# A change to a kernel

A Trainium2 kernel in raw Bass. Each change is traced through the code before it is run; then its result is given, and at the end why.

## The inputs

From the reference program:

~~~python
kernel_name = 'mk_conv_preact_d2_conv_nchw256_r2_909901'
_drawn_inputs = setup_inputs
def setup_inputs(seed: int=0):
    np.random.seed(seed)
    _w = jnp.asarray
    def _rec_inputs():
        import jax
        import jax.numpy as jnp
        _gk = jax.random.key(seed)
        x = -0.000125 + 0.9999 * jax.random.normal(jax.random.fold_in(_gk, 1), (2, 128, 128, 128), jnp.float32)
        return x
    x = _rec_inputs()
    def _L0_conv_setup():
        import jax, jax.numpy as jnp
        import numpy as np
        DIM = 128
        NUM_HEADS = 16
        WS = 8
        key = jax.random.key(seed)
        ks = jax.random.split(key, 6)
        B, C, H, W = (2, DIM, 128, 128)
        std = 1.0 / np.sqrt(C)
        x = jax.random.normal(ks[0], (B, C, H, W), dtype=jnp.float32)
        ac_w = jax.random.normal(ks[1], (C,), dtype=jnp.float32) * std
        ac_b = jax.random.normal(ks[2], (C,), dtype=jnp.float32) * 0.01
        qkv_w = jax.random.normal(ks[3], (3 * C, C), dtype=jnp.float32) * std
        proj_w = jax.random.normal(ks[4], (C, C), dtype=jnp.float32) * std
        proj_b = jax.random.normal(ks[5], (C,), dtype=jnp.float32) * 0.01
        return {'x': x, 'ac_w': ac_w, 'ac_b': ac_b, 'qkv_w': qkv_w, 'proj_w': proj_w, 'proj_b': proj_b}
    _L0_conv_all = _L0_conv_setup()
    _L0_conv_in = {k: v for k, v in _L0_conv_all.items() if k in ('ac_w', 'ac_b', 'qkv_w', 'proj_w', 'proj_b')}
    del _L0_conv_all
    def _L1_conv_setup():
        import jax, jax.numpy as jnp
        import numpy as np
        key = jax.random.key(seed)
        k1, k2, k3 = jax.random.split(key, 3)
        B, C, H, Wd = (16, 128, 56, 56)
        inp = jax.random.normal(k1, (B, C, H, Wd), dtype=jnp.float32)
        W = jax.random.normal(k2, (C, C, 3, 3), dtype=jnp.float32) / np.sqrt(C * 9)
        bias = jax.random.uniform(k3, (C, 1, 1), dtype=jnp.float32)
        return {'inp': inp, 'W': W, 'bias': bias}
    _L1_conv_all = _L1_conv_setup()
    _L1_conv_in = {k: v for k, v in _L1_conv_all.items() if k in ('W', 'bias')}
    del _L1_conv_all
    return {'x': x, 'L0_conv_ac_w': _L0_conv_in['ac_w'], 'L0_conv_ac_b': _L0_conv_in['ac_b'], 'L0_conv_qkv_w': _L0_conv_in['qkv_w'], 'L0_conv_proj_w': _L0_conv_in['proj_w'], 'L0_conv_proj_b': _L0_conv_in['proj_b'], 'L1_conv_W': _L1_conv_in['W'], 'L1_conv_bias': _L1_conv_in['bias']}
def setup_inputs(seed=0):
    import zlib
    import numpy as np
    out = dict(_drawn_inputs(seed))
    spreads = {}
    factors = {'L0_conv_ac_b': 40.345, 'L0_conv_proj_b': 5.661}
    for name, (base, spread) in spreads.items():
        noise = np.random.default_rng([zlib.crc32(name.encode()), seed]).standard_normal(out[name].shape)
        drawn = base * np.exp(spread * noise) if base else spread * noise
        out[name] = jnp.asarray(drawn.astype(out[name].dtype))
    for name, factor in factors.items():
        out[name] = (out[name] * factor).astype(out[name].dtype)
    return out
~~~

## The kernel

This version passes the check below. Parts that the changes do not touch are left out, as marked.

~~~python
from contextlib import ExitStack
import concourse.bass as bass
from concourse import mybir
F32 = mybir.dt.float32
F16 = mybir.dt.float16
ALU = mybir.AluOpType
ACT = mybir.ActivationFunctionType
AX = mybir.AxisListType
P = 128
BATCH = 2
C = 128
SIDE = 128
PIX = SIDE * SIDE
HEADS, HD, WS = 16, 8, 8
WIN = WS * WS
GROUPS, GC = 32, 4
EPS = 1e-5
UW = 8
UT = UW * WIN
UCOL = UW * WS
ACROSS = SIDE // UCOL
UNITS = PIX // UT
HG, HJ = 4, 4
PAIRS = UW // 2
PARTS = 3
ROWS = HJ * HD * PARTS
MROWS = 2 * HJ
HP = HEADS // 2
VC = 4 * HD
BUFS = 3
G_MAX = 6.0
PAIR_MAX = 4096.0
# ... lines 33 to 35 left out
CROWS = 8
CUNITS = SIDE // CROWS
HALO = CROWS + 2
WIDE = SIDE + 2
TAPS = 9
CHUNK = 4
AHEAD = 4
# ... lines 43 to 48 stand in the diff
            return ctx.enter_context(nc.sbuf_tensor(name, shape, dt))
        img = sb("img", [P, SIDE, SIDE])
        q_stack = sb("q_stack", [P, BUFS, HG, UT], F16)
        k_stack = sb("k_stack", [P, BUFS, HG, HJ, UT], F16)
        v_ext = sb("v_ext", [P, BUFS, UW, HP, VC])
# ... lines 54 to 60 left out
        ident = sb("ident", [P, P])
        share = sb("share", [P, P])
        ones = sb("ones", [2, P])
        vecs = sb("vecs", [P, 4])
        st = sb("st", [P, UNITS, 6])
        sc = sb("sc", [P, 24])
        cf = sb("cf", [P, 12])
# ... lines 68 to 76 stand in the diff
        probs = part(1024, 2 * 512).rearrange("p (s t) -> p s t", s=2)
# ... lines 78 to 88 stand in the diff
        c_out = [part(4096 + i * 1024, 1024).rearrange("p (r c) -> p r c", r=CROWS) for i in range(2)]
        raw_qkv = part(0, 384).rearrange("p (t c) -> p t c", t=3)
        raw_proj = part(384, 256).rearrange("p (a c r) -> p a c r", a=2, c=4)
        raw_conv = part(640, C * TAPS).rearrange("p (i k) -> p i k", k=TAPS)
        ps = ctx.enter_context(nc.psum_tensor("ps", [P, 8, 512], F32))
        S_B, ST_B, PV_B, GA, GB = 0, 2, 4, 6, 7
        m4 = sb("m4", [P, HJ])
        names = {}
        def sem(name, per=1):
            s = ctx.enter_context(nc.semaphore(name))
            names[name] = (s, per)
            return s
        aff_done = sem("aff_done"); gpre_done = sem("gpre_done"); g32_done = sem("g32_done")
        g_hi_done = sem("g_hi_done", 2); g_lo_done = sem("g_lo_done", 2)
        q_done = sem("q_done"); k_done = sem("k_done"); v_done = sem("v_done", 2)
# ... lines 104 to 150 stand in the diff
            with eng.Fori(0, (CUNITS - 4) // 2) as t:
                one(t * 2 + 1, 1, False, False)
                one(t * 2 + 2, 0, False, False)
            for t in range(CUNITS - 3, CUNITS):
                one(t, t % 2, False, t == CUNITS - 1)
        def key_major(row, by_window=False):
            if by_window:
                return row.rearrange("p (w k) -> p k w", w=UW)
            return row.rearrange("p (k w) -> p k w", w=UW)
        def peeled(i, k):
            return isinstance(i, int) and i == k
        def before_last(t):
            return 1 if peeled(t, CUNITS - 2) else 0
        def v_heads(bank, parity):
# ... lines 165 to 171 stand in the diff
            sp.dma_start(raw_qkv, qkv_w.rearrange("(t d) c -> d t c", t=3)).then_inc(w_in, 16)
            for a in range(2):
                sp.dma_start(raw_proj[:, a, :, 0:2 * HD], proj_w[:, a * 64:(a + 1) * 64].rearrange("o (c r) -> o c r", r=16)).then_inc(w_in, 16)
            sp.dma_start(raw_conv, conv_w.rearrange("o i h w -> o i (h w)")).then_inc(w_in, 16)
            for i, v in enumerate((ac_w, ac_b, proj_b)):
                sp.dma_start(vecs[:, i:i + 1], v.rearrange("(c a) -> c a", a=1)).then_inc(w_in, 16)
# ... lines 178 to 183 stand in the diff
                    if "B" in on:
                        d, mb = n + 2, (m + 2) % BUFS
                        after(sp, stack_in, d - 1)
                        for s in (q_lo_done, q_hi_done, k_hi_done, k_lo_done):
                            after(sp, s, d)
                        both = stackd[mb].rearrange("a r s t -> r a s t")
                        sp.dma_start(both[:, :, 0:2, :], qk[:, :, :].rearrange("p (a s) t -> p a s t", s=2)).then_inc(qk_sent, 16)
                        sp.dma_start(both[:, :, 2, :], qk[:, 1:3, :]).then_inc(qk_sent, 16)
                        after(sp, qk_sent, d)
# ... lines 193 to 198 stand in the diff
                            sp.dma_start(k_stack[n_r * j:n_r * j + n_r, mb, :, j, :], k_rows[j]).then_inc(stack_in, 16)
                    if "C" in on:
                        d, mb = n + 1, (m + 1) % BUFS
                        after(sp, m_in, d - 1)
                        after(sp, m_hi_done, d)
                        after(sp, m_lo_done, d)
                        sp.dma_start(maxd[mb], m_pair[:, :, :]).then_inc(m_sent, 16)
                        after(sp, m_sent, d)
                        after(sp, st_done, d - BUFS)
                        sp.dma_start(q_stack[ROWS:ROWS + MROWS, mb, :, :].rearrange("r g (p t) -> r (g p) t", p=PAIRS),
                                     maxd[mb].rearrange("(a j) s t -> (j s) a t", j=HJ)).then_inc(m_in, 16)
                iterations(sp, b, one)
                def conv_one(t, par, top, bottom):
                    n = t + b * CUNITS
                    row = t * CROWS
# ... lines 214 to 229 left out
        def _(pool):
# ... lines 231 to 243 left out
            g.affine_select(out=ident[:, :], in_=ident[:, :], compare_op=ALU.not_equal, fill=1.0,
                            base=0, pattern=[[-1, P]], channel_multiplier=1).then_inc(pool_set, 1)
            pool.wait_ge(pool_set, 7)
            sv = share[:, :].rearrange("p (a c) -> p a c", c=GC)
            g.affine_select(out=sv, in_=sv, compare_op=ALU.is_ge, fill=0.0,
                            base=0, pattern=[[-GC, GROUPS], [0, GC]], channel_multiplier=1).then_inc(pool_set, 1)
            pool.wait_ge(pool_set, 8)
            mv = m4[ROWS:P, :]
            g.affine_select(out=mv, in_=mv, compare_op=ALU.is_ge, fill=0.0,
                            base=0, pattern=[[-2, HJ]], channel_multiplier=1).then_inc(pool_set, 1)
            pool.wait_ge(pool_set, 9)
            g.affine_select(out=sv, in_=sv, compare_op=ALU.is_ge, fill=0.0,
                            base=GC - 1, pattern=[[GC, GROUPS], [0, GC]], channel_multiplier=-1).then_inc(pool_set, 1)
            pool.wait_ge(pool_set, 10)
            g.affine_select(out=mv, in_=mv, compare_op=ALU.is_ge, fill=0.0,
                            base=1, pattern=[[2, HJ]], channel_multiplier=-1).then_inc(pool_set, 1)
            pool.wait_ge(pool_set, 11)
            g.memset(k_stack[:, :, :, :, :].bitcast(F32), 0.0).then_inc(pool_set, 1)
# ... lines 262 to 287 stand in the diff
                    after(pool, cev_done, n)
                    g.tensor_tensor(c_out[par][:, :, :], c_out[par][:, :, :],
                                    img[:, bass.ds(t * CROWS, CROWS), :], ALU.add).then_inc(cadd_done, 1)
                conv_units(pool, b, conv_one)
        @block.scalar
        def _(act):
            a = nc.scalar
            for n in COUNTED:
                s, per = names[n]
                act.sem_inc(s, AHEAD * per)
# ... lines 298 to 300 left out
            act.wait_ge(pe_step, 3)
            a.copy(w_hi[:, :, :], ps[:, 0, 0:3 * P].rearrange("p (t d) -> p t d", t=3)).then_inc(act_step, 1)
            act.wait_ge(pe_step, 4)
            a.copy(pw[:, :, :], ps[:, 1, 0:2 * P].rearrange("p (t d) -> p t d", t=2)).then_inc(act_step, 1)
            for j in range(3):
                k0, k1 = 4 * j, min(4 * j + 4, TAPS)
                act.wait_ge(pe_step, 5 + j)
# ... lines 308 to 313 stand in the diff
                        after(act, st_done, n, w + 1)
# ... lines 315 to 347 stand in the diff
                            act.wait_ge(coef_ready, 2 * b + 1)
# ... lines 349 to 369 stand in the diff
                    n = t + b * CUNITS
                    def high(t, n, par, r0, r1):
                        after(act, conv_done, n - 2)
                        a.activation(cx_hi[par][:, r0:r1, 1:1 + SIDE], img[:, bass.ds(t * CROWS - 1 + r0, r1 - r0), :],
                                     ACT.Identity, scale=cf[:, C_SLOPE:C_SLOPE + 1], bias=cf[:, C_OFF:C_OFF + 1]).then_inc(chi_done, 1)
                    if top:
                        act.wait_ge(coef_ready, 2 * b + 2)
# ... lines 377 to 379 left out
                    for c in range(2):
                        after(act, conv_done, n, c + 1)
                        after(act, out_done, n - 2)
                        a.activation(c_out[par][:, CHUNK * c:CHUNK * c + CHUNK, :],
                                     ps[:, 2 * par + c, :].rearrange("p (r c) -> p r c", r=CHUNK), ACT.Identity,
                                     scale=ws[:, R_CONV:R_CONV + 1], bias=vecs[:, 3:4]).then_inc(cev_done, 1)
                conv_units(act, b, conv_one)
        @block.vector
        def _(dve):
            v = nc.vector
            chain = [0]
            def link(ins):
                chain[0] += 1
                ins.then_inc(dve_step, 1)
                dve.wait_ge(dve_step, chain[0])
            dve.wait_ge(w_in, 16 * 8)
            v.tensor_reduce(am[:, 0:1], raw_qkv, AX.XY, ALU.max, apply_absolute_value=True).then_inc(amax_done, 1)
            v.tensor_reduce(am[:, 1:2], raw_conv, AX.XY, ALU.max, apply_absolute_value=True).then_inc(amax_done, 1)
            dve.wait_ge(pe_step, 1)
            link(v.tensor_reduce(am[0:2, 2:3], ps[0:2, 0, 0:P], AX.X, ALU.max))
            dve.wait_ge(pool_set, 7)
            v.tensor_scalar(am[0:2, 4:6], ident[0:2, 0:2], am[0:2, 2:3], None, ALU.mult).then_inc(diag_done, 1)
            dve.wait_ge(pe_step, 2)
            link(v.tensor_scalar(am[:, 6:8], ps[:, 0, 0:2], TINY, None, ALU.max))
            link(v.reciprocal(ws[:, 6:8], am[:, 6:8]))
            for col, src, f in ((S_QKV, ws[:, 6:7], QKV_SCALE), (S_CONV, ws[:, 7:8], CONV_SCALE),
                                (R_QKV, am[:, 6:7], 1.0 / QKV_SCALE), (R_CONV, am[:, 7:8], 1.0 / CONV_SCALE)):
# ... lines 407 to 412 stand in the diff
            for i in range(UNITS):
                dve.wait_ge(x_in[i // 8], 16)
                last = v.bn_stats(st[:, i, :], flat[:, i * UT:(i + 1) * UT])
            link(last)
            def norm(k):
# ... lines 418 to 420 left out
                v.bn_aggr(sc[:, 0:2], st[:, :, :].rearrange("p u s -> p (u s)")).then_inc(aggr_done, 1)
# ... lines 422 to 425 left out
                v.tensor_tensor(dev, t1, var, ALU.add).then_inc(dev_done, 1)
                dve.wait_ge(gvar_done, k + 1)
                v.tensor_scalar(gv, ps[:, GA, 1:2], EPS, None, ALU.add).then_inc(var_done, 1)
# ... lines 429 to 436 left out
            for c in range(3):
                if c == 0:
                    dve.wait_ge(act_step, 1)
                    link(v.tensor_tensor(w_lo[:, :, :], ps[:, 0, 0:3 * P].rearrange("p (t d) -> p t d", t=3), w_hi[:, :, :], ALU.subtract))
                k0, k1 = 4 * c, min(4 * c + 4, TAPS)
# ... lines 442 to 448 stand in the diff
            for b in range(BATCH):
                gm, r, t0, t1 = norm(2 * b)
                link(v.tensor_tensor(t0, r, vecs[:, 0:1], ALU.mult))
                link(v.tensor_tensor(t1, t0, gm, ALU.mult))
                link(v.tensor_tensor(sc[:, 9:10], vecs[:, 1:2], t1, ALU.subtract))
                link(v.tensor_tensor(cf[:, A_SLOPE:A_SLOPE + 1], t0, r, ALU.mult))
                link(v.tensor_tensor(cf[:, A_OFF:A_OFF + 1], sc[:, 9:10], r, ALU.mult))
                v.tensor_copy(cf[:, A_MEAN:A_MEAN + 1], gm).then_inc(coef_ready, 1)
# ... lines 457 to 474 stand in the diff
                            if p == 0 and h == 0:
                                after(dve, mt_done, n)
                            v.tensor_reduce(m_all[:, 0, 2 * h:2 * h + 2, p, :],
                                            ps[:, S_B + h, :].rearrange("p (g j k) -> p g j k", g=2, k=WIN), AX.X,
                                            ALU.max).then_inc(max_done, 1)
# ... lines 480 to 500 stand in the diff
                        after(dve, g32_done, n + 2)
                        v.scalar_tensor_tensor(out=gpre.rearrange("p (r c) -> p r c", r=WS),
                                               in0=img[:, bass.ds(row, WS), bass.ds(col, UCOL)],
# ... lines 504 to 524 stand in the diff
                gm, r, t0, t1 = norm(2 * b + 1)
                link(v.tensor_copy(cf[:, C_SLOPE:C_SLOPE + 1], r))
                link(v.tensor_tensor(t0, gm, r, ALU.mult))
                v.tensor_scalar(cf[:, C_OFF:C_OFF + 1], t0, -1.0, None, ALU.mult).then_inc(coef_ready, 1)
                dve.wait_ge(coef_ready, 2 * b + 2)
                for buf in cx_hi + cx_lo:
                    v.memset(buf[:, :, 0:WIDE:WIDE - 1], 0.0).then_inc(pads_zero, 1)
                for buf in (cx_hi[0], cx_lo[0]):
                    v.memset(buf[:, 0, 1:1 + SIDE], 0.0).then_inc(pads_zero, 1)
                def conv_one(t, par, top, bottom):
                    n = t + b * CUNITS
                    def low(t, n, par, r0, r1):
                        rows = cx32[:, r0:r1, :]
                        after(dve, clo_done, n - 1)
                        v.tensor_scalar(rows, img[:, bass.ds(t * CROWS - 1 + r0, r1 - r0), :],
                                        cf[:, C_SLOPE:C_SLOPE + 1], cf[:, C_OFF:C_OFF + 1], ALU.mult, ALU.add).then_inc(cx_done, 1)
# ... lines 541 to 566 left out
        def _(pe):
            t_ = nc.tensor
# ... lines 569 to 594 left out
            for b in range(BATCH):
                norm(2 * b)
                def one(i, m, on):
                    n = i + b * UNITS
                    def project(which, bank, event):
                        mb = (m + 2) % BUFS
                        three(ps[:, bank, :], w_hi[:, which, :], w_lo[:, which, :],
                              g_hi[:, mb, :, 0, :], g_lo[:, mb, :, 0, :]).then_inc(event, 1)
                    def v_rows(h):
                        mb = (m + 2) % BUFS
                        bank = GA + h
                        if h == 0:
                            after(pe, q_lo_done, n + 2)
                        else:
                            after(pe, k_lo_done, n + 2)
                        for w in range(4 * h, 4 * h + 4):
                            twice = [g[:, mb, w, :, :].rearrange("p e q -> p (e q)") for g in (g_hi, g_lo)]
# ... lines 612 to 619 stand in the diff
                            after(pe, max_done, n + 1, 2 * p + h - 1)
                            for gg in range(2):
                                for w in range(2):
# ... lines 623 to 630 stand in the diff
                        after(pe, exp_done, n, w - 1)
# ... lines 632 to 639 stand in the diff
                        if w % 4 == 0:
                            after(pe, o_done, n - 1, w // 4 + 1)
                        for hp in range(HP):
                            a, c = hp // 4, hp % 4
                            col = (w % 4) * P + a * WIN
                            mm = t_.matmul(ps[32 * c:32 * c + 32, PV_B + w // 4, col:col + WIN],
                                           v_ext[:, m, w, hp, :], probs[:, w % 2, hp * WIN:(hp + 1) * WIN],
                                           start=True, stop=True)
                        mm.then_inc(pv_done, 1)
                    def output(d):
                        after(pe, o_done, d)
                        for a in range(2):
                            mm = t_.matmul(ps[:, GB, :], pw[:, a, :], o_n[:, :, a, :], start=(a == 0), stop=(a == 1))
                        mm.then_inc(proj_done, 1)
                    if "B" in on:
# ... lines 655 to 690 stand in the diff
                    n = t + b * CUNITS
                    after(pe, chi_done, n)
                    after(pe, clo_done, n)
                    if top:
                        pe.wait_ge(pads_zero, 8 * b + 6)
                    if bottom:
                        pe.wait_ge(pads_zero, 8 * b + 8)
                    for c in range(2):
                        after(pe, cev_done, n - 2, c + 1)
                        for k in range(TAPS):
                            rows = slice(CHUNK * c + k // 3, CHUNK * c + k // 3 + CHUNK)
                            cols = slice(k % 3, k % 3 + SIDE)
                            mm = three(ps[:, 2 * par + c, :], c_hi[:, k, :], c_lo[:, k, :],
                                       cx_hi[par][:, rows, cols], cx_lo[par][:, rows, cols],
                                       first=(k == 0), last=(k == TAPS - 1))
# ... lines 706 to 726 left out
~~~

## The check

Each version is built for the chip and then run in the instruction-level simulator with its race detector on. The run must end, and the outputs must be finite and agree with the reference within bounds. A version can fail by a data race, a semaphore race, a deadlock, NaN or inf, wrong values, a read of memory that it has not written, or a refusal by the build. The simulator fills memory that was never written with NaN and refuses most reads of bytes that still belong to an earlier tile.

## Change 1, to the kernel above

~~~diff
--- before.py
+++ after.py
@@ -43,6 +43,7 @@
 def build(nc, x, ac_w, ac_b, qkv_w, proj_w, proj_b, conv_w, conv_b, out):
     stackd = nc.dram_tensor("stack_scratch", [BUFS, 2, P, PARTS, UT], F16, kind="Internal").ap()
     maxd = nc.dram_tensor("max_scratch", [BUFS, PAIRS * HEADS, 2, P], F16, kind="Internal").ap()
+    zerod = nc.dram_tensor("zero_scratch", [MROWS, HG, UT], F16, kind="Internal").ap()
     ctx = ExitStack()
     with ctx:
         def sb(name, shape, dt=F32):
@@ -68,9 +69,8 @@
         am = sb("am", [P, 8])
         ws = sb("ws", [P, 8])
         m_all = sb("m_all", [P, 2, HG, PAIRS, HJ])
-        tick = sb("tick", [P, 1])
         m_pair = sb("m_pair", [PAIRS * HEADS, 2, P], F16)
-        work = sb("work", [P, 6912])
+        work = sb("work", [P, 6656])
         def part(at, n):
             return work[:, at:at + n]
         qk = part(0, 1024).bitcast(F16).rearrange("p (s t) -> p s t", s=4)
@@ -78,11 +78,11 @@
         aff = part(2048, 512)
         gpre = part(2560, 512)
         g32 = part(3072, 512)
-        rden = part(3584, 512)
-        rsh = part(4096, 512)
+        sums = part(3584, 512)
+        guess = part(4096, 512)
+        recip = part(6144, 512)
         o_n = part(4608, 1024).rearrange("p (w a q) -> p w a q", w=UW, a=2)
         res = part(5632, 512)
-        n16 = HALO * WIDE
         cx_hi = [part(i * 652, 650).bitcast(F16).rearrange("p (r c) -> p r c", r=HALO) for i in range(2)]
         cx_lo = [part(1304 + i * 652, 650).bitcast(F16).rearrange("p (r c) -> p r c", r=HALO) for i in range(2)]
         cx32 = part(2608, HALO * SIDE).rearrange("p (r c) -> p r c", r=HALO)
@@ -104,47 +104,50 @@
         q_hi_done = sem("q_hi_done"); q_lo_done = sem("q_lo_done")
         k_hi_done = sem("k_hi_done"); k_lo_done = sem("k_lo_done")
         v_even_done = sem("v_even_done", 2); v_odd_done = sem("v_odd_done", 2)
-        qk_sent = sem("qk_sent", 32); stack_in = sem("stack_in", 80)
+        qk_sent = sem("qk_sent", 32); stack_in = sem("stack_in", 96)
         s_done = sem("s_done", 8); max_done = sem("max_done", 8)
         mt_done = sem("mt_done"); m_hi_done = sem("m_hi_done"); m_lo_done = sem("m_lo_done")
         m_sent = sem("m_sent", 16); m_in = sem("m_in", 16)
         st_done = sem("st_done", 8); exp_done = sem("exp_done", 8); pv_done = sem("pv_done", 8)
-        rden_done = sem("rden_done", 2); rsh_done = sem("rsh_done", 2); o_done = sem("o_done", 2)
+        sums_done = sem("sums_done", 2); ln_done = sem("ln_done", 2); guess_done = sem("guess_done", 2)
+        near_done = sem("near_done", 2); recip_done = sem("recip_done", 2); o_done = sem("o_done", 2)
         proj_done = sem("proj_done"); res_done = sem("res_done"); x1_done = sem("x1_done")
         bn_done = sem("bn_done")
         chi_done = sem("chi_done"); cx_done = sem("cx_done"); clo_done = sem("clo_done")
         conv_done = sem("conv_done", 2); cev_done = sem("cev_done", 2); cadd_done = sem("cadd_done")
         out_done = sem("out_done", 16); next_in = sem("next_in", 16); nbn_done = sem("nbn_done")
         settled = sem("settled")
-        w_in = sem("w_in"); x_in = [sem(f"x_in{i}") for i in range(4)]
+        zeros_out = sem("zeros_out"); w_in = sem("w_in"); x_in = [sem(f"x_in{i}") for i in range(4)]
         pool_set = sem("pool_set"); pe_step = sem("pe_step"); act_step = sem("act_step")
         dve_step = sem("dve_step"); coef_ready = sem("coef_ready"); pads_zero = sem("pads_zero")
         aggr_done = sem("aggr_done"); gmean_done = sem("gmean_done"); dev_done = sem("dev_done")
         gvar_done = sem("gvar_done"); var_done = sem("var_done"); root_done = sem("root_done")
         amax_done = sem("amax_done"); diag_done = sem("diag_done"); scaled_done = sem("scaled_done")
         COUNTED = [n for n in names if n not in (
-            "settled w_in x_in0 x_in1 x_in2 x_in3 pool_set pe_step act_step dve_step coef_ready pads_zero "
+            "settled zeros_out w_in x_in0 x_in1 x_in2 x_in3 pool_set pe_step act_step dve_step coef_ready pads_zero "
             "amax_done diag_done scaled_done aggr_done gmean_done dev_done gvar_done var_done root_done".split())]
         def after(eng, s, unit, k=None):
             name = next(n for n, (h, _) in names.items() if h is s)
             per = names[name][1]
             eng.wait_ge(s, unit * per + (AHEAD * per + (per if k is None else k)))
             if eng is nc.sync:
-                eng.sem_inc(settled, 1)
+                settle(eng)
+        def settle(eng):
+            eng.sem_inc(settled, 1)
         def pixels(u):
             return (u // ACROSS) * WS, (u % ACROSS) * UCOL
         block = ctx.enter_context(nc.Block())
         def iterations(eng, b, one):
             def active(i):
-                return {s for s, lead in (("G", 3), ("B", 2), ("C", 1), ("D", 0), ("R", -1))
+                return {s for s, lead in (("G", 3), ("B", 2), ("C", 1), ("D", 0), ("R", -1), ("X", -2))
                         if 0 <= i + lead < UNITS}
-            first, turns = 1, (UNITS - 4) // BUFS
+            first, turns = 2, (UNITS - 5) // BUFS
             for i in range(-3, first):
                 one(i, i % BUFS, active(i))
             with eng.Fori(0, turns) as t:
                 for k in range(BUFS):
                     one(t * BUFS + (first + k), (first + k) % BUFS, active(first))
-            for i in range(first + turns * BUFS, UNITS + 1):
+            for i in range(first + turns * BUFS, UNITS + 2):
                 one(i, i % BUFS, active(i))
         def conv_units(eng, b, one):
             one(0, 0, True, False)
@@ -165,7 +168,7 @@
             rows = slice(64 * parity, 64 * parity + 64)
             return ps[rows, bank, :].rearrange("p (w h e d) -> p w h e d", w=4, e=2, d=HD)[:, :, :, parity, :]
         A_SLOPE, A_OFF, A_MEAN, C_SLOPE, C_OFF = 0, 1, 2, 3, 4
-        S_QKV, S_CONV, R_QKV, R_CONV, R_EXP = 0, 1, 2, 3, 4
+        S_QKV, S_CONV, R_QKV, R_CONV, R_EXP, R_RES = 0, 1, 2, 3, 4, 5
         @block.sync
         def _(sp):
             sp.wait_ge(pool_set, 1)
@@ -178,6 +181,9 @@
             sp.dma_start(vecs[:, 3:4], conv_b.rearrange("c a b -> c (a b)")).then_inc(w_in, 16)
             for i in range(4):
                 sp.dma_start(img[:, 32 * i:32 * i + 32, :], x[0, :, 32 * i:32 * i + 32, :]).then_inc(x_in[i], 16)
+            sp.wait_ge(pool_set, 12)
+            sp.dma_start(zerod, k_stack[0:MROWS, 0, :, 0, :]).then_inc(zeros_out, 16)
+            sp.wait_ge(zeros_out, 16)
             for b in range(BATCH):
                 def one(i, m, on):
                     n = i + b * UNITS
@@ -193,6 +199,7 @@
                         after(sp, st_done, d - BUFS)
                         sp.dma_start(q_stack[0:ROWS, mb, :, :],
                                      stackd[mb, 0].rearrange("(g r) s t -> (r s) g t", g=HG)).then_inc(stack_in, 16)
+                        sp.dma_start(q_stack[ROWS:ROWS + MROWS, mb, :, :], zerod).then_inc(stack_in, 16)
                         k_rows = stackd[mb, 1].rearrange("(g j d) s t -> j (d s) g t", g=HG, j=HJ)
                         for j in range(HJ):
                             n_r = HD * PARTS
@@ -262,26 +269,35 @@
             pool.wait_ge(pool_set, 12)
             g.memset(v_ext[:, :, :, :, :], 0.0).then_inc(pool_set, 1)
             pool.wait_ge(pool_set, 13)
+            g.memset(q_stack[ROWS:P, :, :, :], 0.0).then_inc(pool_set, 1)
+            pool.wait_ge(pool_set, 14)
             ve = v_ext[:, :, :, :, :].rearrange("p m w h v -> p (m w h) v")
             g.memset(ve[0:64, :, 2 * HD:3 * HD], 1.0).then_inc(pool_set, 1)
-            pool.wait_ge(pool_set, 14)
+            pool.wait_ge(pool_set, 15)
             g.memset(ve[64:P, :, 3 * HD:4 * HD], 1.0).then_inc(pool_set, 1)
-            pool.wait_ge(pool_set, 15)
+            pool.wait_ge(pool_set, 16)
             for b in range(BATCH):
                 def one(i, m, on):
                     n = i + b * UNITS
+                    def nearness(d, h):
+                        after(pool, guess_done, d, h + 1)
+                        after(pool, o_done, d, h)
+                        g.tensor_tensor(recip, sums, guess, ALU.mult).then_inc(near_done, 1)
+                    if "X" in on:
+                        row, col = pixels(i - 2)
+                        here = img[:, bass.ds(row, WS), bass.ds(col, UCOL)]
+                        after(pool, res_done, n - 2)
+                        g.tensor_tensor(here, here, res.rearrange("p (r c) -> p r c", r=WS), ALU.add).then_inc(x1_done, 1)
                     if "R" in on:
-                        d = n - 1
-                        row, col = pixels(i - 1)
-                        here = img[:, bass.ds(row, WS), bass.ds(col, UCOL)]
-                        after(pool, res_done, d)
-                        g.tensor_tensor(here, here, res.rearrange("p (r c) -> p r c", r=WS), ALU.add).then_inc(x1_done, 1)
+                        nearness(n - 1, 1)
                     if "G" in on:
                         d, mb = n + 3, m % BUFS
                         after(pool, g_hi_done, d)
                         for e in range(2):
                             g.tensor_tensor(g_lo[:, mb, :, e, :], g32.rearrange("p (w q) -> p w q", w=UW),
                                             g_hi[:, mb, :, e, :], ALU.subtract).then_inc(g_lo_done, 1)
+                    if "D" in on:
+                        nearness(n, 0)
                 iterations(pool, b, one)
                 def conv_one(t, par, top, bottom):
                     n = t + b * CUNITS
@@ -308,6 +324,7 @@
                 a.copy(c_hi[:, k0:k1, :], ps[:, 2 + j, 0:(k1 - k0) * P].rearrange("p (t d) -> p t d", t=k1 - k0)).then_inc(act_step, 1)
             for b in range(BATCH):
                 root(2 * b)
+                act.preload_act_table_set("natural_log_exp_and_others")
                 def one(i, m, on):
                     n = i + b * UNITS
                     def exps(w):
@@ -315,33 +332,17 @@
                         after(act, pv_done, n, w - 1)
                         a.activation(probs[:, w % 2, :], ps[:, ST_B + w % 2, :], ACT.Exp,
                                      scale=ws[:, R_EXP:R_EXP + 1]).then_inc(exp_done, 1)
-                    if "B" in on:
-                        after(act, q_done, n + 2)
-                        after(act, qk_sent, n + 1)
-                        a.copy(qk[:, 1, :], ps[:, GA, :]).then_inc(q_hi_done, 1)
-                        after(act, k_done, n + 2)
-                        a.copy(key_major(qk[:, 2, :]), key_major(ps[:, GB, :], True)).then_inc(k_hi_done, 1)
-                    if "D" in on:
-                        exps(0)
-                    for h in range(2):
-                        if "B" in on:
-                            mb = (m + 2) % BUFS
-                            after(act, v_done, n + 2, h + 1)
-                            after(act, pv_done, n + 2 - BUFS)
-                            a.copy(v_ext[0:64, mb, 4 * h:4 * h + 4, :, 0:HD],
-                                   v_heads(GA + h, 0)).then_inc(v_even_done, 1)
-                        if "D" in on:
-                            exps(1 + h)
-                    if "D" in on:
-                        exps(3)
-                    if "R" in on:
-                        after(act, proj_done, n - 1)
-                        after(act, x1_done, n - 2)
-                        a.activation(res.rearrange("p (y n x) -> p n y x", y=WS, n=UW),
-                                     ps[:, GB, :].rearrange("p (n y x) -> p n y x", y=WS, n=UW), ACT.Identity,
-                                     scale=ws[:, R_QKV:R_QKV + 1], bias=vecs[:, 2:3]).then_inc(res_done, 1)
-                    if "D" in on:
-                        exps(4)
+                    def guesses(d, h):
+                        after(act, sums_done, d, h + 1)
+                        a.activation(guess, sums, ACT.Ln).then_inc(ln_done, 1)
+                        after(act, ln_done, d, h + 1)
+                        a.activation(guess, guess, ACT.Exp, scale=-1.0).then_inc(guess_done, 1)
+                    def v_even(h):
+                        mb = (m + 2) % BUFS
+                        after(act, v_done, n + 2, h + 1)
+                        after(act, pv_done, n + 2 - BUFS)
+                        a.copy(v_ext[0:64, mb, 4 * h:4 * h + 4, :, 0:HD],
+                               v_heads(GA + h, 0)).then_inc(v_even_done, 1)
                     if "G" in on:
                         row, col = pixels(i + 3)
                         if peeled(i, -3):
@@ -349,21 +350,47 @@
                         after(act, gpre_done, n + 2)
                         a.activation(aff.rearrange("p (r c) -> p r c", r=WS), img[:, bass.ds(row, WS), bass.ds(col, UCOL)],
                                      ACT.Identity, scale=cf[:, A_SLOPE:A_SLOPE + 1], bias=cf[:, A_OFF:A_OFF + 1]).then_inc(aff_done, 1)
-                    if "D" in on:
-                        exps(5)
-                    if "C" in on:
-                        after(act, mt_done, n + 1)
-                        after(act, m_sent, n)
-                        a.mul(m_pair[:, 0, :], ps[0:PAIRS * HEADS, GA, 0:P], 1.0 / PAIR_MAX).then_inc(m_hi_done, 1)
-                    if "D" in on:
-                        exps(6)
+                    if "B" in on:
+                        after(act, q_done, n + 2)
+                        after(act, qk_sent, n + 1)
+                        a.copy(qk[:, 1, :], ps[:, GA, :]).then_inc(q_hi_done, 1)
+                        after(act, k_done, n + 2)
+                        a.copy(key_major(qk[:, 2, :]), key_major(ps[:, GB, :], True)).then_inc(k_hi_done, 1)
+                    if "R" in on:
+                        guesses(n - 1, 1)
+                    if "D" in on:
+                        exps(0)
+                    if "B" in on:
+                        v_even(0)
+                    if "D" in on:
+                        exps(1)
                     if "G" in on:
                         after(act, g32_done, n + 3)
                         after(act, v_done, n)
                         for e in range(2):
                             a.copy(g_hi[:, m % BUFS, :, e, :], g32.rearrange("p (w q) -> p w q", w=UW)).then_inc(g_hi_done, 1)
                     if "D" in on:
+                        exps(2)
+                    if "B" in on:
+                        v_even(1)
+                    if "D" in on:
+                        for w in (3, 4, 5):
+                            exps(w)
+                    if "C" in on:
+                        after(act, mt_done, n + 1)
+                        after(act, m_sent, n)
+                        a.mul(m_pair[:, 0, :], ps[0:PAIRS * HEADS, GA, 0:P], 1.0 / PAIR_MAX).then_inc(m_hi_done, 1)
+                    if "D" in on:
+                        exps(6)
+                    if "R" in on:
+                        after(act, proj_done, n - 1)
+                        after(act, x1_done, n - 2)
+                        a.activation(res.rearrange("p (y n x) -> p n y x", y=WS, n=UW),
+                                     ps[:, GB, :].rearrange("p (n y x) -> p n y x", y=WS, n=UW), ACT.Identity,
+                                     scale=ws[:, R_RES:R_RES + 1], bias=vecs[:, 2:3]).then_inc(res_done, 1)
+                    if "D" in on:
                         exps(7)
+                        guesses(n, 0)
                 iterations(act, b, one)
                 root(2 * b + 1)
                 def conv_one(t, par, top, bottom):
@@ -407,6 +434,7 @@
                 link(v.tensor_scalar(ws[:, col:col + 1], src, f, None, ALU.mult))
             link(v.tensor_scalar(ws[:, 5:6], ws[:, R_QKV:R_QKV + 1], HD ** -0.5, None, ALU.mult))
             link(v.tensor_tensor(ws[:, R_EXP:R_EXP + 1], ws[:, 5:6], ws[:, R_QKV:R_QKV + 1], ALU.mult))
+            link(v.tensor_scalar(ws[:, R_RES:R_RES + 1], ws[:, R_QKV:R_QKV + 1], -1.0, None, ALU.mult))
             v.tensor_scalar(raw_qkv, raw_qkv, ws[:, S_QKV:S_QKV + 1], None, ALU.mult).then_inc(scaled_done, 1)
             v.tensor_scalar(raw_conv, raw_conv, ws[:, S_CONV:S_CONV + 1], None, ALU.mult).then_inc(scaled_done, 1)
             flat = img[:, :, :].rearrange("p r c -> p (r c)")
@@ -442,7 +470,7 @@
                 dve.wait_ge(act_step, 3 + c)
                 link(v.tensor_tensor(c_lo[:, k0:k1, :], ps[:, 2 + c, 0:(k1 - k0) * P].rearrange("p (t d) -> p t d", t=k1 - k0),
                                      c_hi[:, k0:k1, :], ALU.subtract))
-            dve.wait_ge(pool_set, 15)
+            dve.wait_ge(pool_set, 16)
             for j in range(HJ):
                 rows = k_stack[ROWS:ROWS + MROWS, :, :, j, :].rearrange("p m g t -> p (m g) t")
                 link(v.tensor_scalar(rows, rows, m4[ROWS:ROWS + MROWS, j:j + 1], None, ALU.add))
@@ -457,18 +485,25 @@
                 dve.wait_ge(coef_ready, 2 * b + 1)
                 def one(i, m, on):
                     n = i + b * UNITS
+                    def sum_rows(d, h):
+                        after(dve, pv_done, d, 4 * h + 4)
+                        after(dve, recip_done, d, h)
+                        settle(dve)
+                        v.stream_shuffle(sums, ps[:, PV_B + h, :], [16 + j % 16 for j in range(32)]).then_inc(sums_done, 1)
                     def divide(d, h):
-                        after(dve, pv_done, d, 4 * h + 4)
-                        after(dve, o_done, d, h)
-                        v.reciprocal(rden, ps[:, PV_B + h, :]).then_inc(rden_done, 1)
-                        after(dve, rden_done, d, h + 1)
-                        v.memset(tick[:, :], 0.0)
-                        v.stream_shuffle(rsh, rden, [16 + j % 16 for j in range(32)]).then_inc(rsh_done, 1)
-                        after(dve, rsh_done, d, h + 1)
+                        after(dve, near_done, d, h + 1)
+                        v.scalar_tensor_tensor(out=recip, in0=recip, scalar=-2.0, in1=guess,
+                                               op0=ALU.add, op1=ALU.mult).then_inc(recip_done, 1)
+                        after(dve, recip_done, d, h + 1)
                         after(dve, proj_done, d - 1)
                         v.tensor_tensor(o_n[:, 4 * h:4 * h + 4, :, :],
                                         ps[:, PV_B + h, :].rearrange("p (w a q) -> p w a q", w=4, a=2),
-                                        rsh.rearrange("p (w a q) -> p w a q", w=4, a=2), ALU.mult).then_inc(o_done, 1)
+                                        recip.rearrange("p (w a q) -> p w a q", w=4, a=2), ALU.mult).then_inc(o_done, 1)
+                    def v_odd(h):
+                        after(dve, v_done, n + 2, h + 1)
+                        after(dve, pv_done, n + 2 - BUFS)
+                        v.tensor_copy(v_ext[64:P, (m + 2) % BUFS, 4 * h:4 * h + 4, :, HD:2 * HD],
+                                      v_heads(GA + h, 1)).then_inc(v_odd_done, 1)
                     def row_max(p):
                         for h in range(2):
                             after(dve, s_done, n + 1, 2 * p + h + 1)
@@ -480,21 +515,8 @@
                     if peeled(i, 0) and b:
                         after(dve, out_done, b * CUNITS - 1)
                     if "R" in on:
-                        divide(n - 1, 1)
-                    if "B" in on:
-                        after(dve, q_hi_done, n + 2)
-                        v.tensor_tensor(qk[:, 0, :], ps[:, GA, :], qk[:, 1, :], ALU.subtract).then_inc(q_lo_done, 1)
-                        after(dve, k_hi_done, n + 2)
-                        v.tensor_tensor(key_major(qk[:, 3, :]), key_major(ps[:, GB, :], True), key_major(qk[:, 2, :]),
-                                        ALU.subtract).then_inc(k_lo_done, 1)
-                    for p in range(PAIRS):
-                        if "C" in on:
-                            row_max(p)
-                        if "B" in on and p < 2:
-                            after(dve, v_done, n + 2, p + 1)
-                            after(dve, pv_done, n + 2 - BUFS)
-                            v.tensor_copy(v_ext[64:P, (m + 2) % BUFS, 4 * p:4 * p + 4, :, HD:2 * HD],
-                                          v_heads(GA + p, 1)).then_inc(v_odd_done, 1)
+                        divide(n - 1, 0)
+                        sum_rows(n - 1, 1)
                     if "G" in on:
                         row, col = pixels(i + 3)
                         after(dve, aff_done, n + 3)
@@ -504,21 +526,42 @@
                                                scalar=cf[:, A_MEAN:A_MEAN + 1],
                                                in1=aff.rearrange("p (r c) -> p r c", r=WS),
                                                op0=ALU.subtract, op1=ALU.mult).then_inc(gpre_done, 1)
+                    if "B" in on:
+                        after(dve, q_hi_done, n + 2)
+                        v.tensor_tensor(qk[:, 0, :], ps[:, GA, :], qk[:, 1, :], ALU.subtract).then_inc(q_lo_done, 1)
+                        after(dve, k_hi_done, n + 2)
+                        v.tensor_tensor(key_major(qk[:, 3, :]), key_major(ps[:, GB, :], True), key_major(qk[:, 2, :]),
+                                        ALU.subtract).then_inc(k_lo_done, 1)
+                    if "G" in on:
                         after(dve, gpre_done, n + 3)
                         after(dve, g_lo_done, n + 2)
                         v.tensor_scalar(g32.rearrange("p (n y x) -> p y n x", n=UW, y=WS),
                                         gpre.rearrange("p (y n x) -> p y n x", y=WS, n=UW),
                                         0.0, G_MAX, ALU.max, ALU.min).then_inc(g32_done, 1)
-                    if "D" in on:
-                        divide(n, 0)
+                    if "C" in on:
+                        row_max(0)
+                    if "B" in on:
+                        v_odd(0)
+                    if "C" in on:
+                        row_max(1)
+                    if "R" in on:
+                        divide(n - 1, 1)
+                    if "C" in on:
+                        row_max(2)
+                    if "B" in on:
+                        v_odd(1)
+                    if "C" in on:
+                        row_max(3)
+                    if "D" in on:
+                        sum_rows(n, 0)
                     if "C" in on:
                         after(dve, m_hi_done, n + 1)
                         v.scalar_tensor_tensor(out=m_pair[:, 1, :], in0=ps[0:PAIRS * HEADS, GA, 0:P], scalar=1.0 / PAIR_MAX,
                                                in1=m_pair[:, 0, :], op0=ALU.mult, op1=ALU.subtract).then_inc(m_lo_done, 1)
-                    if "R" in on:
-                        row, col = pixels(i - 1)
-                        after(dve, x1_done, n - 1)
-                        v.bn_stats(st[:, bass.ds(i - 1, 1), :].rearrange("p a s -> p (a s)"),
+                    if "X" in on:
+                        row, col = pixels(i - 2)
+                        after(dve, x1_done, n - 2)
+                        v.bn_stats(st[:, bass.ds(i - 2, 1), :].rearrange("p a s -> p (a s)"),
                                    img[:, bass.ds(row, WS), bass.ds(col, UCOL)]).then_inc(bn_done, 1)
                 iterations(dve, b, one)
                 after(dve, bn_done, (b + 1) * UNITS - 1)
@@ -612,8 +655,8 @@
                             o = ps[:, bank, (w % 4) * P:(w % 4 + 1) * P]
                             mm = three(o, twice[0], twice[1], w_hi[:, 2, :], w_lo[:, 2, :])
                         mm.then_inc(v_done, 1)
-                    def keys(buf, rows, g, j0, j1, w):
-                        return k_stack[rows, buf, g, j0:j1, :].rearrange("p j (k n) -> p (j k) n", n=UW)[:, :, w]
+                    def keys(buf, g, j0, j1, w):
+                        return k_stack[:, buf, g, j0:j1, :].rearrange("p j (k n) -> p (j k) n", n=UW)[:, :, w]
                     def scores(p):
                         mb = (m + 1) % BUFS
                         for h in range(2):
@@ -623,8 +666,8 @@
                                     win = 2 * p + w
                                     tok = slice(win * WIN, (win + 1) * WIN)
                                     mm = t_.matmul(ps[64 * w:64 * w + 64, S_B + h, gg * 256:gg * 256 + 256],
-                                                   q_stack[0:ROWS, mb, 2 * h + gg, tok],
-                                                   keys(mb, slice(0, ROWS), 2 * h + gg, 0, HJ, win), start=True, stop=True)
+                                                   q_stack[:, mb, 2 * h + gg, tok],
+                                                   keys(mb, 2 * h + gg, 0, HJ, win), start=True, stop=True)
                             mm.then_inc(s_done, 1)
                     def scores_t(w):
                         tok = slice(w * WIN, (w + 1) * WIN)
@@ -632,8 +675,8 @@
                         for hp in range(HP):
                             g, j = hp // 2, 2 * (hp % 2)
                             mm = t_.matmul(ps[:, ST_B + w % 2, hp * WIN:(hp + 1) * WIN],
-                                           keys(m, slice(0, ROWS + MROWS), g, j, j + 2, w),
-                                           q_stack[0:ROWS + MROWS, m, g, tok], start=True, stop=True)
+                                           keys(m, g, j, j + 2, w),
+                                           q_stack[:, m, g, tok], start=True, stop=True)
                         mm.then_inc(st_done, 1)
                     def weigh(w):
                         after(pe, exp_done, n, w + 1)
@@ -655,36 +698,55 @@
                         after(pe, g_hi_done, n + 2)
                         after(pe, g_lo_done, n + 2)
                         after(pe, m_lo_done, n)
+                        after(pe, v_even_done, n + 1)
+                        after(pe, v_odd_done, n + 1)
                         project(0, GA, q_done)
                         after(pe, res_done, n - 2)
                         project(1, GB, k_done)
-                    for w in range(UW):
-                        if "C" in on and w < PAIRS:
-                            if w == 0:
-                                after(pe, stack_in, n + 1)
-                            scores(w)
-                        if "D" in on:
-                            if w == 0:
-                                after(pe, m_in, n)
+                    if "C" in on:
+                        after(pe, stack_in, n + 1)
+                        scores(0)
+                    if "D" in on:
+                        after(pe, m_in, n)
+                        scores_t(0)
+                    if "C" in on:
+                        scores(1)
+                    if "D" in on:
+                        scores_t(1)
+                    if "B" in on:
+                        v_rows(0)
+                    if "D" in on:
+                        weigh(0)
+                    if "C" in on:
+                        scores(2)
+                    if "D" in on:
+                        scores_t(2)
+                        weigh(1)
+                    if "B" in on:
+                        v_rows(1)
+                    if "C" in on:
+                        scores(3)
+                    if "D" in on:
+                        for w in (3, 4, 5):
                             scores_t(w)
-                            if w > 0:
-                                weigh(w - 1)
-                        if "B" in on and w < 2:
-                            v_rows(w)
-                        if "R" in on and w == 2:
-                            if "B" in on:
-                                after(pe, v_even_done, n + 2)
-                                after(pe, v_odd_done, n + 2)
-                            output(n - 1)
-                        if "C" in on and w == 4:
-                            after(pe, max_done, n + 1)
-                            if "B" in on:
-                                after(pe, v_even_done, n + 2, 1)
-                                after(pe, v_odd_done, n + 2, 1)
-                            t_.transpose(ps[:, GA, 0:P], m_all[:, :, :, :, :].rearrange("p e g a j -> p (e g a j)"),
-                                         ident[:, :]).then_inc(mt_done, 1)
-                    if "D" in on:
-                        weigh(UW - 1)
+                            weigh(w - 1)
+                    if "R" in on:
+                        if "B" in on:
+                            after(pe, v_even_done, n + 2)
+                            after(pe, v_odd_done, n + 2)
+                        output(n - 1)
+                    if "C" in on:
+                        after(pe, max_done, n + 1)
+                        if "B" in on:
+                            after(pe, v_even_done, n + 2, 1)
+                            after(pe, v_odd_done, n + 2, 1)
+                        t_.transpose(ps[:, GA, 0:P], m_all[:, :, :, :, :].rearrange("p e g a j -> p (e g a j)"),
+                                     ident[:, :]).then_inc(mt_done, 1)
+                    if "D" in on:
+                        for w in (6, 7):
+                            scores_t(w)
+                            weigh(w - 1)
+                        weigh(7)
                 iterations(pe, b, one)
                 norm(2 * b + 1)
                 def conv_one(t, par, top, bottom):
~~~

### Trace

**Step 1. Inventory.**
- Scratch: `zerod`, [8, 4, 512] F16.
- `tick`, `rden`, `rsh`, `n16` go; `sums` (3584), `guess` (4096) and `recip` (6144) come; `work` shrinks to 6656 words.
- Semaphores: `stack_in` per 96; new `sums_done`, `ln_done`, `guess_done`, `near_done`, `recip_done`, `zeros_out`; `settle` is also used on the vector queue.
- `iterations`: stage "X" at lead -2, `first` 2, end `UNITS + 2`. New column `R_RES`.
- sync: zeros out of `k_stack`, then into `q_stack[96:104]`.
- gpsimd: memset of `q_stack[ROWS:P]`, `pool_set` to 16, `nearness`, X.
- scalar: table preload, `guesses`, reordering.
- vector: wait 16, `sum_rows`, new `divide`, reordering, bn_stats in X.
- tensor: scores over all 128 rows, new waits, reordering.

**Step 2. Loop bounds.** UNITS = 32, so `turns = (32 - 5) // 3 = 9`. Peeled i runs -3..1, the loop covers 2..28, and the tail 29..33. At i = 2 X handles unit 0; at i = 28 G handles 31; so `active(2)` holds all six stages throughout. At i = 33 X handles 31. Slots are `(2 + k) % 3`, which equals i % 3. No unit is lost or repeated.

**Step 3. `stack_in` arithmetic.** Per unit there is one q DMA, one zero DMA and four k DMAs: 6 × 16 = 96. `after(sp, stack_in, d - 1)` keeps the next unit's increments from filling this one's count. The constant matches.

**Step 4. Who writes rows 96..127 that the scores now read?** `scores` reads `q_stack[:, mb, ...]`. Rows 0..95 come from `stackd`, 96..103 from `zerod`, 104..127 from the gpsimd memset numbered 14. In `k_stack`, rows 96..103 hold the finite mask from `m4`, the others zero, so the extra products are zero. The memset reaches the tensor engine through `dve.wait_ge(pool_set, 16)`, `q_lo_done`, the sync DMA and `stack_in`.
`zerod` itself: `sp.wait_ge(pool_set, 12)` follows the `k_stack` memset, the twelfth increment (`pool.wait_ge(pool_set, 11)` stands before it). Shapes [8, 4, 512] agree at both ends, and `zeros_out` is awaited before any consumer. The Trainium skill's page on DMA makes the full 16 mean landed, which is the count used.

**Step 5. Can the zeros clobber a live maximum?** The zero DMA for d follows `after(sp, st_done, d - BUFS)`, so the slot's last `scores_t` is finished. The maxima for d are sent after `m_lo_done`, which follows `mt_done`, `max_done`, all scores of d, and hence `stack_in` of d. Zero, score read, maximum, transposed score read: each pair is ordered.

**Step 6. The reciprocal's formula.** `guess = exp(-ln s)`, then `recip = s * guess`, then `(recip - 2) * guess`, near -1/s. `o_n` is therefore negative, and `R_RES = -R_QKV` restores the sign in `res` while the bias stays as it was. `R_EXP` still uses `R_QKV`. PV rows 16..31 of each quadrant are the sums, and the mask `16 + j % 16` spreads them, so Ln sees positive numbers on every lane. All 128 rows are written: c = 0..3, 32 rows each.

**Step 7. Hazards on `sums`, `guess`, `recip`.**
- `sum_rows(d, h)` waits `recip_done, d, h`, that is the previous half's Newton step, which followed `near_done`, which followed `guess_done`. Both earlier readers of `sums` are through.
- Ln overwrites `guess` after `sums_done`, which follows that same `recip_done`; the vector's and gpsimd's reads of `guess` are over.
- `nearness` overwrites `recip` after `o_done, d, h`, the last multiply.
- Same-engine chains carry waits: `ln_done` before Exp, `recip_done` before the multiply. The vector page warns that the automatic DRAIN after every op does not protect such reads; these waits do.

**Step 8. Overlaps inside `work`.** `recip` ends at 6656, exactly the new size, and c_out ends at 6144. `guess` lies in `c_out[0]`. Could batch 1 write it while an output DMA still reads? At i = 0 the vector waits `out_done, b * CUNITS - 1`, before its first `sum_rows(32, 0)`, and Ln needs that. `res` is later still, behind `o_done`.

**Step 9. Deadlock walk, middle trip i = 10 (b = 0, n = 10).**
- Vector: `divide(9, 0)` needs gpsimd's D of trip 9, which needs `guesses(9, 0)` at the end of scalar's trip 9, which needs `sum_rows(9, 0)`, vector trip 9. All earlier.
- `sum_rows(9, 1)` needs pv count 8 of unit 9, from `weigh(7)` in trip 9, fed by `exps(7)`, which stands before `guesses(9, 0)`.
- Scalar: aff, q/k copies, then `guesses(9, 1)`, with its sums ready. gpsimd: X needs `res_done` of 8 (scalar trip 9), then `nearness(9, 1)` needs `o_done` of `divide(9, 0)`.
- Vector `divide(9, 1)` stands after `row_max(1)`. Tensor reaches `scores(2)` and waits max count 3 only, supplied by `row_max(1)`; `scores(3)` needs count 5, after `divide(9, 1)`, which waits on no later tensor work.
- `exps(2)` stands behind `g_hi`, which needs `g32_done` of 13; the vector issues that before `row_max(0)`. `v_even(1)` needs `v_rows(1)`, placed before `weigh(2)`.
- `output(9)` needs `v_odd(1)`, after `row_max(2)`; fine. The transpose needs `row_max(3)`. `res` needs `x1_done` of 8, X of this trip. `sum_rows(10, 0)` needs pv count 4, from `weigh(3)`.
No cycle appears.

**Step 10. Ends.** At i = 30..32 B is off, so `output(n - 1)` has no printed wait on `res_done(n - 2)` before overwriting GB. Is that a race? gpsimd waits `res_done, n - 2` in X before it issues `nearness(n - 1, 1)`, which leads to `recip_done`, `o_done` and then `output`. X is on at 30..32, so the chain closes it. At i = -2 the wait `res_done, -4` is for 1, met by the preset of 4.

**Step 11. PSUM banks.** `sum_rows` reads bank 4 while `weigh(4..7)` writes bank 5; re-entry to each bank waits `o_done, n - 1, w // 4 + 1`. `v_even` and `v_odd` share a bank but use partitions 0..63 and 64..127, other quadrants. GA's `project` waits `m_lo_done`, `v_even_done` and `v_odd_done`.

**Step 12. Legality.** gpsimd's new multiply uses SBUF only. The shuffle reads PSUM from the vector engine, which may read it. `settle(dve)` raises a semaphore that no printed line waits on. The scalar page lists `natural_log_exp_and_others` with exp and ln, with cheap functions in every set; whether the builder has `preload_act_table_set` is not visible. The left-out lines of `norm` and `root` cannot be judged.

**Step 13. Weighing.** Nothing found is certain or even likely to fail. The riskiest new access is Ln's overwrite of the single `guess` buffer; `after(dve, recip_done, d, h)` in `sum_rows` closes it. Remaining doubt lies with the builder's treatment of the shuffle from PSUM and of the table preload. The forecast is a pass.

Verdict before the run: it passes the check (chance of passing: 81 in 100).

### Result

The version passed the check.

## Why change 1 passed

A near version failed with a data race:

~~~text
PsumBankConflict: PSUM bank conflict (core 0): PE WRITE(ps) and the earlier DVE READ(ps) both use PSUM bank 6, partitions 64-95, and nothing orders them: the earlier instruction is DVE instruction #80 and engine PE is only synchronized with DVE instructions through #79.
Prior Instruction I-3304 : DVE TensorCopy wait:S[pv_done]>=16 out=[dt.float32@v_ext_set+393224:[[6144, 64], [32, 32], [1, 8]]] in=[dt.float32@ps_set+265224:[[4096, 64], [16, 32], [1, 8]]]  update:S[v_odd_done]++1
[cut]
~~~

From that version to this one:

~~~diff
--- before.py
+++ after.py
@@ -489,4 +489,5 @@
                         after(dve, pv_done, d, 4 * h + 4)
                         after(dve, recip_done, d, h)
+                        settle(dve)
                         v.stream_shuffle(sums, ps[:, PV_B + h, :], [16 + j % 16 for j in range(32)]).then_inc(sums_done, 1)
                     def divide(d, h):
@@ -698,4 +699,6 @@
                         after(pe, g_lo_done, n + 2)
                         after(pe, m_lo_done, n)
+                        after(pe, v_even_done, n + 1)
+                        after(pe, v_odd_done, n + 1)
                         project(0, GA, q_done)
                         after(pe, res_done, n - 2)
~~~

The change could most easily have broken bank 6 (`GA`) in the pipeline's fill. The old vector order put the `v_ext` odd copy before the write of `g32`. The wait in `project` on `g_hi_done` for unit 1, which follows `g32_done`, therefore also covered the copy of unit 0. The change puts `g32` before `v_odd(0)`, so that cover is gone.

In later trips the transpose waits on `v_odd_done`, and `project` then waits on `m_lo_done`. At i = -2 "C" is off, so there is no transpose, and at i = -1 the wait on `m_lo_done` is met by the preset. Only `after(pe, v_odd_done, n + 1)` orders the pair there. On the scalar queue `v_even(0)` stands before the `g_hi` copies, so `g_hi_done` still covers it; `after(pe, v_even_done, n + 1)` is needed for `v_even(1)`, which stands after them and reads bank 7 (`GB`), the bank that `project(1, GB, k_done)` overwrites.

The near version lacks both lines. Its named read is `v_odd(0)` of unit 0: input offset 265224 is partition 64 plus 3080 floats, in bank 6, and `pv_done` ≥ 16 gives n + 2 = 0. The PE write is likely `project(0, GA, q_done)` for unit 1. The rule comes from the message and the PSUM page: two engines on one bank and quadrant must be ordered. `settle(dve)` adds no wait to PE, so it cannot close this pair.

On a chip. No chip run of this version is shown, and a pass in the simulator leaves that open.

The trace in hindsight. The forecast was right. Step 11 names the deciding waits, "GA's `project` waits `m_lo_done`, `v_even_done` and `v_odd_done`", but does not show why `m_lo_done` fails at i = -1, nor that the reordering removed the old cover; step 13 ranks the `guess` buffer as riskiest instead.

Step 9 is false in "waits max count 3 only": with `2 * p + h - 1`, `scores(2)` waits for 3 at h = 0 and 4 at h = 1. `row_max(0)` and `row_max(1)` give four increments, so no cycle follows. `scores(3)` likewise needs 5 and then 6, both met once `row_max(2)` is done.

Step 12 leaves the left-out lines of `norm` and `root` unjudged. The pass settles, for this check, the doubts of steps 12 and 13 about the table preload and that of step 13 about the shuffle from PSUM.

To carry over. When a change reorders instructions on one engine of a software pipeline, check which PSUM readers were covered only by a later increment on that queue. Test each reused bank in the fill trips, where stages that carry the other waits are off.
